# Spectral filtering, frequency-domain patch correlation and local convolution on images

A Trainium2 kernel in raw Bass, and a series of changes to it. Each change is traced through the code, then its result is given.

`patch_correlate` runs sixteen steps `t`. The tensor engine's `project` fills `acc` from split weights, `transform` takes the split projections into `freq`, and `back` turns the products in `pf` into `o_ps`. The scalar engine evacuates `acc` and `freq[0]`, the vector engine forms `pf` and copies `o_ps` into `store`, and GpSimd makes the low parts with `rest` and adds `store` into `sums`. Each engine has its own instruction order, and inside the block only counting semaphores such as `src_low`, `pf_ready`, `o_done` and `o_out` order one engine against another. Earlier, `build_filters` writes filter taps arranged by lag to `scratch["filters"]`, and `convolve` multiplies them with shifted copies of the spectrum rows.

## The inputs

The reference program's inputs, by name, type and shape:

~~~text
x: float32 [4, 128, 128, 16]
L0_conv_h0: float32 [16, 16, 1, 1]
L0_conv_numerators: float32 [4, 16, 16, 8, 8]
L0_conv_denumerator: float32 [16, 16, 8, 8]
L1_conv_Wq: float32 [8, 8, 16, 4096]
L1_conv_bq: float32 [4096]
L1_conv_Wk: float32 [8, 8, 16, 4096]
L1_conv_bk: float32 [4096]
L1_conv_Wv: float32 [8, 8, 16, 4096]
L1_conv_bv: float32 [4096]
L1_conv_ln_scale: float32 [16]
L1_conv_ln_bias: float32 [16]
L1_conv_Wout: float32 [8, 8, 64, 1024]
L1_conv_bout: float32 [1024]
L2_conv_filters: float32 [3, 3, 16, 16]
L2_conv_bias: float32 [16]
L3_conv_h0: float32 [16, 16, 1, 1]
L3_conv_numerators: float32 [4, 16, 16, 8, 8]
L3_conv_denumerator: float32 [16, 16, 8, 8]
~~~

## The kernel

This version passes the check below. Parts that the changes do not touch are left out, as marked.

~~~python
from contextlib import ExitStack
import numpy as np
import concourse.bass as bass
from concourse import mybir
ALU = mybir.AluOpType
ACT = mybir.ActivationFunctionType
AX = mybir.AxisListType
F32 = mybir.dt.float32
def allocators(nc, ctx, prefix):
    sems = []
    def clear():
        nc.clear_and_free_semaphores(sems)
        nc.all_engine_barrier()
    ctx.callback(clear)
    def sb(name, shape, dt=F32):
        return ctx.enter_context(nc.sbuf_tensor(prefix + name, shape, dt))
    def ps(name, shape):
        return ctx.enter_context(nc.psum_tensor(prefix + name, shape, F32))
    def sem(name):
        sems.append(nc.alloc_semaphore(name=prefix + name))
        return sems[-1]
    return sb, ps, sem
L, FW, B, C = 128, 64, 4, 16
LAGS = 4
ROW = L + LAGS
def dft_tables():
    f64 = np.float64
    n = np.arange(L, dtype=f64)
    tau = 2 * np.pi
    p = np.repeat(np.arange(1, 9), 8).astype(f64)
    q = np.tile(np.arange(1, 9), 8).astype(f64)
    edge = [(a, b) for a in range(9) for b in range(9) if a == 0 or b == 0]
    taps = np.zeros((65, FW + 1, 2, L))
    for fw in range(FW + 1):
        ang = tau * (np.outer(p, n) + (q * fw)[:, None]) / L
        taps[:64, fw, 0], taps[:64, fw, 1] = np.cos(ang), -np.sin(ang)
        e = sum(np.exp(-1j * tau * (n * a + fw * b) / L) for a, b in edge)
        taps[64, fw, 0], taps[64, fw, 1] = e.real, e.imag
    ang = tau * np.outer(n, n) / L
    inv_h = np.stack([np.cos(ang), np.sin(ang), -np.sin(ang)], 1)[:, :, ::-1] / L
    s = np.arange(FW, dtype=f64)
    fwd = np.zeros((2, L, 2, FW))
    fwd[0, :, 0], fwd[0, :, 1] = np.cos(tau * np.outer(n, s) / L), -np.sin(tau * np.outer(n, s) / L)
    fwd[0, :, 1, 0] = (-1.0) ** n
    odd = tau * np.outer(n, 2 * s + 1) / (2 * L)
    fwd[1, :, 0], fwd[1, :, 1] = np.cos(odd), -np.sin(odd)
    back = np.zeros((2, FW, L))
    back[0], back[1] = 2 * np.cos(tau * np.outer(s, n) / L) / L, -2 * np.sin(tau * np.outer(s, n) / L) / L
    back[0, 0], back[1, 0] = 1.0 / L, (-1.0) ** n / L
    back = back.reshape(L, L)
    respread = np.zeros((L, 2, FW, 2))
    for c in range(2):
        for k in range(FW):
            respread[c * FW + k, 0, k, c] = 1.0
    respread[:, 1] = (back @ fwd[1].reshape(L, 2 * FW)).reshape(L, 2, FW).transpose(0, 2, 1)
    respread = respread.reshape(L, L // 4, 4, 2).transpose(0, 1, 3, 2)
    inv = np.zeros((2, FW, 2, L))
    for par in range(2):
        a = tau * np.outer(2 * s + par, n) / (2 * L)
        inv[0, :, par], inv[1, :, par] = np.cos(a) / L, -np.sin(a) / L
    inv[0, 0, 0] = 0.5 / L
    inv[1, 0, 0] = 0.5 * (-1.0) ** n / L
    return {
        "taps": taps.reshape(65, -1), "inv_h": inv_h.reshape(L, -1),
# ... lines 65 to 67 left out
def patch_tables():
    f64 = np.float64
    u, v = np.repeat(np.arange(8), 8), np.tile(np.arange(8), 8)
# ... lines 71 to 90 left out
GROUPS = L // 4
def split_high(eng, out, src):
    return eng.activation(out, src, ACT.Copy)
def split_low(eng, out, src, high):
    return eng.tensor_tensor(out, src, high.bitcast(F32), ALU.subtract)
def split_product(pe, out, w, x, first, last):
    pe.matmul(out, w[0], x[0], start=first, stop=False)
    pe.matmul(out, w[0], x[1], start=False, stop=False)
    return pe.matmul(out, w[1], x[0], start=False, stop=last)
def build_filters(nc, io, scratch, const):
    QUARTERS, PAIRS = 8, 64
    BLOCKS = [list(range(4 * n, 4 * n + 4)) for n in range(15)] + [[60, 61], [62, 63], [FW]]
    NB = len(BLOCKS)
    KB, PIECES = L // 8, 8
    with ExitStack() as ctx:
# ... lines 106 to 139 left out
        def table_load(eng, blk):
            fws = BLOCKS[blk]
            eng.dma_start(table[:, blk % 2, 0:len(fws)],
                          const["taps"][:, fws[0] * 2 * L:(fws[-1] + 1) * 2 * L]).then_inc(table_in[blk % 2], 16)
        @block.sync
        def _(sp):
            for layer in range(2):
                for ab_ in range(2):
                    src = io[("den", "num")[ab_] + str(layer)].rearrange("(t a) b p q -> t (a b) (p q)", t=2)
                    for t in range(2):
                        sp.dma_start(raw[:, layer * 4 + ab_ * 2 + t, :], src[t]).then_inc(raw_in, 16)
            sp.dma_start(ident[:], const["ident"]).then_inc(raw_in, 16)
            sp.dma_start(inv_h[:], const["inv_h"]).then_inc(consts_in, 16)
            sp.dma_start(respread_raw[:], const["respread"]).then_inc(consts_in, 16)
            for layer in range(2):
# ... lines 155 to 161 left out
            def store(q, jp, piece):
                if piece == 0:
                    for k in range(2):
                        sp.wait_ge(far_out[k], q * KB + 9 + 8 * jp)
                at = slice(GROUPS // PIECES * piece, GROUPS // PIECES * (piece + 1))
                sp.dma_start(scratch["filters"][at, :, q, jp].rearrange("g p n -> p g n"),
                             stage[:, jp, at].rearrange("p g m s k -> p g (m s k)")).then_inc(stored[jp], 16)
            def step(q):
                for blk in range(NB):
                    sp.wait_ge(ab_ready, q * NB + blk - 1)
                    table_load(sp, blk)
                    if 2 <= blk < 10 and not (isinstance(q, int) and q == 1):
                        store(q - 2, 1, blk - 2)
                    if blk >= 10:
                        store(q - 1, 0, blk - 10)
# ... lines 177 to 184 left out
        def transform_taps(q, blk):
# ... lines 186 to 189 left out
            for k in range(len(BLOCKS[blk])):
                for part in range(2):
                    mm = nc.tensor.matmul(ab[blk % 2][:, k, part], table[:, blk % 2, k, part],
                                          taps_ab[:, q], start=True, stop=True)
            mm.then_inc(ab_ready, 1)
        LAG_GROUPS, SLOT_UNITS = [range(0)] * NB, [range(0)] * NB
        for n in range(4):
# ... lines 197 to 201 left out
        def lag_tile(half, g):
            return lags[:, half, g // 4 % 2, :, 4 * (g % 4):4 * (g % 4) + 4, :].rearrange("p k i l -> p i k l")
        def to_lags(q, k, g):
# ... lines 205 to 207 left out
            for m in range(4):
# ... lines 209 to 214 left out
                mm = nc.tensor.matmul(hi, re, inv_h[:, 1], start=False, stop=True)
            mm.then_inc(mid_ready, 1)
        def to_slots(q, u):
            kb = u % KB
# ... lines 219 to 221 left out
            for j in range(2):
                mm = split_product(nc.tensor, far[u % 2][:, :, j], [lags[:, m, j, 2 * (KB - 1 - kb):2 * (KB - kb)].rearrange("p k i l -> p (k i l)") for m in range(2)],
                                   [respread[:, m] for m in range(2)], True, True)
            mm.then_inc(far_ready, 1)
        @block.tensor
        def _(pe):
# ... lines 228 to 234 left out
            def turn_back(q, k, blk):
                if blk == 1:
                    pe.wait_ge(spec_ready, q + 1)
                for g in LAG_GROUPS[blk]:
                    to_lags(q, k, g)
                for u in SLOT_UNITS[blk]:
                    to_slots(q, u)
            def step(q, k):
                for blk in range(NB):
                    transform_taps(q + 1, blk)
                    turn_back(q, k, blk)
# ... lines 246 to 265 left out
            def lags_out(q, g):
                if g % 8 == 0 and not (isinstance(q, int) and q == 0 and g == 0):
                    act.wait_ge(far_ready, q * 2 * KB + 2 * g)
                act.wait_ge(mid_ready, q * 16 + g + 1)
                split_high(nc.scalar, lag_tile(0, g), mid[g % 2][:].rearrange("p i (k l) -> p i k l", l=LAGS)).then_inc(lags_high, 1)
            def slots_out(q, u):
                jp, kb = u // KB, u % KB
                act.wait_ge(far_ready, q * 2 * KB + u + 1)
                if kb == 0 and not (isinstance(q, int) and q == 0):
                    act.wait_ge(stored[jp], 16 * PIECES * q)
                nc.scalar.activation(stage[:, jp, :, :, :, kb], far[u % 2][:].rearrange("p g j (c s) -> p g (j c) s", c=2),
                                     ACT.Copy).then_inc(far_out[u % 2], 1)
            for k in range(2):
                act.sem_inc(far_out[k], 1)
            def step(q):
                for blk in range(NB):
                    split_den(q + 1, blk)
                    for g in LAG_GROUPS[blk]:
                        lags_out(q, g)
                    for u in SLOT_UNITS[blk]:
                        slots_out(q, u)
# ... lines 287 to 299 left out
        def _(dve):
# ... lines 301 to 319 left out
            for layer in range(2):
                at = slice(4 * layer, 4 * layer + 4)
                nc.vector.tensor_tensor(taps_ab[:, at, 1], taps_ab[:, at, 1], h0_taps[:, at], ALU.add).then_inc(taps_ready, 1)
            dve.wait_ge(respread_split, 1)
            split_low(nc.vector, respread[:, 1], respread_raw[:], respread[:, 0]).then_inc(respread_split, 1)
# ... lines 325 to 335 left out
            def lags_rest(q, g):
                dve.wait_ge(lags_high, q * 16 + g + 1)
                split_low(nc.vector, lag_tile(1, g), mid[g % 2][:].rearrange("p i (k l) -> p i k l", l=LAGS), lag_tile(0, g)).then_inc(lags_low, 1)
            def step(q):
                for blk in range(NB):
                    quotient(q + 1, blk)
                    for g in LAG_GROUPS[blk]:
                        lags_rest(q, g)
# ... lines 344 to 351 left out
        def _(pool):
            def magnitude(q, blk):
                n, f, s = q * NB + blk, len(BLOCKS[blk]), blk % 2
                pool.wait_ge(den_ready, n + 1)
                if not (isinstance(q, int) and n < 2):
                    pool.wait_ge(rec_ready, n - 1)
                nc.gpsimd.tensor_tensor(mag[:, s, 0:f], sq[:, s, 0:f, 0], sq[:, s, 0:f, 1], ALU.add).then_inc(mag_ready, 1)
            def combine(q, k):
                magnitude(q, 0)
# ... lines 361 to 380 left out
                nc.gpsimd.tensor_tensor(spec[:, k, 0, :, 0], spec[:, k, 0, :, 0], nyq[:, 1], ALU.subtract)
                nc.gpsimd.tensor_tensor(spec[:, k, 1, :, 0], spec[:, k, 1, :, 0], nyq[:, 0], ALU.add).then_inc(spec_ready, 1)
            combine(0, 0)
            combine(1, 1)
# ... lines 385 to 387 left out
def spectrum(nc, image, source, scratch, const, tag):
    with ExitStack() as ctx:
# ... lines 390 to 430 left out
        def _(dve):
# ... lines 432 to 448 left out
            nc.vector.scalar_tensor_tensor(out=spread[:], in0=sample[:, :, :, 2], scalar=1.0 / 128, in1=dev[:],
                                           op0=ALU.mult, op1=ALU.add).then_inc(spread_ready, 1)
            dve.wait_ge(sum_ready, 2)
            nc.vector.tensor_reduce(var[:], tot[:].rearrange("p (n s) -> p n s", s=2), AX.X, ALU.add).then_inc(var_ready, 1)
            dve.wait_ge(std_ready, 1)
            nc.vector.reciprocal(rstd[:], std[:]).then_inc(rstd_ready, 1)
# ... lines 455 to 463 left out
        def _(act):
# ... lines 465 to 467 left out
            for u in range(2 * C):
                act.wait_ge(freq_ready, u + 1)
                if u >= 4:
                    act.wait_ge(stored[u % 4], 32 * (u // 4))
                nc.scalar.activation(rows[:, u % 4, :, LAGS:ROW], freq[u % 2][:], ACT.Copy).then_inc(rows_ready, 1)
        @block.tensor
        def _(pe):
            def turn_channel(i):
                if i >= 4:
                    pe.wait_ge(cols_ready, i - 3)
                for b in range(B):
                    mm = nc.tensor.transpose(turn[i % 4][:, b], image[:, b, :, i], ident[:])
                mm.then_inc(turn_ready, 1)
            pe.wait_ge(consts_in, 48)
            if source is not None:
# ... lines 483 to 487 left out
            nc.tensor.matmul(tot[:].rearrange("p (n s) -> p n s", s=2), average[:],
                             stats[:].rearrange("p n (s k) -> p n s k", k=3)[:, :, :, 1], start=True, stop=True).then_inc(sum_ready, 1)
            pe.wait_ge(mean_ready, 1)
            pe.wait_ge(spread_ready, 1)
            nc.tensor.matmul(tot[:], average[:], spread[:].rearrange("p n s -> p (n s)"), start=True, stop=True).then_inc(sum_ready, 1)
            for i in range(C):
                pe.wait_ge(cols_ready, i + 1)
                for par in range(2):
                    u = 2 * i + par
                    if u >= 2:
                        pe.wait_ge(rows_ready, u - 1)
                    nc.tensor.matmul(freq[par][:], fwd_w[:, par], cols[:, i], start=True, stop=True).then_inc(freq_ready, 1)
                if i + 4 < C:
                    turn_channel(i + 4)
def convolve(nc, layer, scratch, tag):
    KB, RING, HALVES = L // 8, 4, 2
    RUN = 4 * B * ROW - LAGS
    with ExitStack() as ctx:
# ... lines 506 to 516 left out
        def load(eng, g, k):
            eng.dma_start(filt[0:64, k].rearrange("p h j c n -> p h (j c n)"),
                          scratch["filters"][bass.ds(g, 1), :, 4 * layer:4 * layer + 4].rearrange("o (h p) q j n -> p (o h) (q j n)", h=HALVES)
                          ).then_inc(filt_in[k], 16)
            at = scratch["spectrum"].rearrange("c i s n -> (c i) (s n)")[:, bass.ds(4 * B * ROW * g, 4 * B * ROW)]
            eng.dma_start(shifted[:, k].rearrange("p s b h -> p (s b h)")[:, 0:RUN],
                          bass.AP(tensor=at.tensor, offset=at.offset + 1, ap=[[L * B * ROW, 2 * C], [1, LAGS], [1, RUN]])).then_inc(rows_in[k], 16)
        def block_of(k, lower, column, first):
            return filt[64 * lower:64 * lower + 64, k, :, :, column, KB * first:4 * KB].rearrange("p h j n -> p (h j) n")
        @block.sync
        def _(sp):
            for k in range(RING):
                load(sp, k, k)
            with sp.Fori(1, GROUPS // RING) as n:
                for k in range(RING):
                    sp.wait_ge(group_done, RING * (n - 1) + k + 1)
                    load(sp, RING * n + k, k)
        @block.tensor
        def _(pe):
            def groups(n):
                for k in range(RING):
# ... lines 538 to 545 left out
                    for kb in range(KB):
                        for h in (1, 0):
                            lag = 8 * kb + LAGS * (HALVES - 1 - h)
                            for s in range(4):
                                mm = nc.tensor.matmul(
                                    acc[k][32 * s:32 * s + 32, :, lag:L],
                                    filt[:, k, h, :, :, KB * s + kb].rearrange("p j c -> p (j c)"),
                                    shifted[:, k, s, :, 0:L - lag], start=lag == 0, stop=lag == L - LAGS)
                    mm.then_inc(group_done, 1)
            groups(0)
            with pe.Fori(1, GROUPS // RING) as n:
                groups(n)
        @block.vector
        def _(dve):
            def copy(n, k):
                dve.wait_ge(filt_in[k], 16 * (n + 1))
                first = isinstance(n, int) and n == 0 and k == 0
                nc.vector.tensor_copy(block_of(k, 1, 1, first), block_of(k, 0, 0, first)).then_inc(copied, 1)
            def drain(n, k):
                dve.wait_ge(group_done, RING * n + k + 1)
                if not isinstance(n, int):
                    dve.wait_ge(stored[k], 16 * n)
                nc.vector.tensor_copy(out[:, k], acc[k][:]).then_inc(acc_out[k], 1)
            def dc_and_nyquist():
                dve.wait_ge(filt_in[0], 16)
                nc.vector.tensor_copy(filt[64:128, 0, :, :, 1, 0:KB], filt[0:64, 0, :, :, 1, 0:KB]).then_inc(cleared, 1)
                nc.vector.memset(filt[64:128, 0, :, :, 0, 0:KB], 0.0)
                dve.wait_ge(cleared, 1)
                nc.vector.memset(filt[0:64, 0, :, :, 1, 0:KB], 0.0).then_inc(cleared, 1)
# ... lines 575 to 588 left out
        def _(act):
            def negate(n, k):
                act.wait_ge(filt_in[k], 16 * (n + 1))
                first = isinstance(n, int) and n == 0 and k == 0
                nc.scalar.activation(block_of(k, 1, 0, first), block_of(k, 0, 1, first), ACT.Copy, scale=-1.0).then_inc(negated, 1)
            def store(n, k):
                act.wait_ge(acc_out[k], n + 1)
                act.dma_start(scratch["products"][bass.ds(4 * (RING * n + k), 4)].rearrange("s j c n -> (s j c) n"),
                              out[:, k].rearrange("p b h -> p (b h)")).then_inc(stored[k], 16)
# ... lines 598 to 609 left out
def back_to_image(nc, image, out_dram, scratch, const, tag):
    QUARTERS = 4
    UNITS = [(quarter, b) for quarter in range(QUARTERS) for b in range(B)]
    with ExitStack() as ctx:
# ... lines 614 to 621 left out
        def _(sp):
            sp.dma_start(inv_w[:], const["inv_w"]).then_inc(consts_in, 16)
            for quarter in range(QUARTERS):
                for par in range(2):
                    for c in range(2):
                        sp.dma_start(prod[FW * c:FW * (c + 1), quarter, par].rearrange("p j b h -> p j (b h)"),
                                     scratch["products"][FW * par:FW * (par + 1), 4 * quarter:4 * quarter + 4, c]).then_inc(prod_in[quarter], 16)
        @block.tensor
        def _(pe):
            pe.wait_ge(consts_in, 16)
            for u, (quarter, b) in enumerate(UNITS):
# ... lines 633 to 636 left out
                for j in range(4):
                    for par in range(2):
                        mm = nc.tensor.matmul(img[u % 4][:, j], prod[:, quarter, par, j, b], inv_w[:, par],
                                              start=par == 0, stop=par == 1)
                mm.then_inc(done, 1)
        @block.vector
        def _(dve):
            for u, (quarter, b) in enumerate(UNITS):
                dve.wait_ge(done, u + 1)
                at = image[:, b, :, 4 * quarter:4 * quarter + 4]
                nc.vector.tensor_tensor(at, at, img[u % 4][:].rearrange("p j w -> p w j"), ALU.add).then_inc(added, 1)
        @block.scalar
        def _(act):
            if out_dram is not None:
                for b in range(B):
                    act.wait_ge(added, 4 * (QUARTERS - 1) + b + 1)
                    act.dma_start(out_dram[b], image[:, b]).then_inc(out_stored, 16)
                act.wait_ge(out_stored, 16 * B)
PATCHES = 1024
N = 512
def slabs(w):
    return w.rearrange("r s c (d n) -> d (s c) r n", d=8)
def moments_tensors(sb, ps):
    return (sb("average", [128, 128]), sb("eps", [128, 1]), sb("stats", [128, B, 8, 6]), sb("dev", [128, B, 16]),
            sb("spread", [128, B, 16]), sb("var", [128, B]), sb("std", [128, B]), ps("tot", [128, B, 16]))
def to_patches(nc, io, image, mean, rstd, raw, scratch, const, tag):
    with ExitStack() as ctx:
# ... lines 664 to 684 left out
        def _(pe):
            pe.wait_ge(ident_in, 16)
            for t in range(16):
                if t >= 4:
                    pe.wait_ge(moved, t - 3)
                for k in range(4):
                    b, ww = (4 * t + k) // 16, (4 * t + k) % 16
                    mm = nc.tensor.transpose(turn[t % 4][:, k], image[:, b, 8 * ww:8 * ww + 8, :].rearrange("h s c -> h (s c)"),
                                             ident[:])
                mm.then_inc(turned, 1)
            pe.wait_ge(average_in, 16)
            pe.wait_ge(stats_ready, 8 * B)
            nc.tensor.matmul(tot[:], average[:], sample[:, :, :, 1], start=True, stop=True).then_inc(sum_ready, 1)
            pe.wait_ge(step, 5)
            nc.tensor.matmul(tot[:], average[:], spread[:], start=True, stop=True).then_inc(sum_ready, 1)
        @block.scalar
        def _(act):
            for t in range(16):
                act.wait_ge(turned, t + 1)
                nc.scalar.activation(xt[:, :, 64 * t:64 * t + 64], turn[t % 4][:].rearrange("p k (h r) -> p r (k h)", r=8),
                                     ACT.Copy).then_inc(moved, 1)
            act.wait_ge(step, 6)
            nc.scalar.activation(std[:], var[:], ACT.Sqrt, bias=eps[:, 0:1]).then_inc(std_ready, 1)
        @block.vector
        def _(dve):
# ... lines 710 to 714 left out
            dve.wait_ge(sum_ready, 1)
            nc.vector.tensor_reduce(mean[:], tot[:], AX.X, ALU.add).then_inc(step, 1)
            dve.wait_ge(step, 2)
            nc.vector.tensor_tensor(dev[:], sample[:, :, :, 1], mean[:].unsqueeze(2).broadcast_to([128, B, 16]),
# ... lines 719 to 722 left out
            nc.vector.scalar_tensor_tensor(out=spread[:], in0=sample[:, :, :, 2], scalar=1.0 / 128, in1=dev[:],
                                           op0=ALU.mult, op1=ALU.add).then_inc(step, 1)
            dve.wait_ge(sum_ready, 2)
            nc.vector.tensor_reduce(var[:], tot[:], AX.X, ALU.add).then_inc(step, 1)
            dve.wait_ge(std_ready, 1)
            nc.vector.reciprocal(rstd[:], std[:]).then_inc(step, 1)
            dve.wait_ge(step, 7)
def patch_correlate(nc, io, half, x, mean, rstd, raw, store, sums, scratch, const, tag):
    with ExitStack() as ctx:
# ... lines 732 to 756 left out
        STEPS = 16
# ... lines 758 to 766 left out
                                 ).then_inc(bias_in, 16)
            sp.dma_start(gather[:], const["patch_back"]).then_inc(consts_in, 16)
            sp.wait_ge(x_low, 2)
            sp.dma_start(raw[1], w_dram[1][0]).then_inc(raw_in[1], 16)
            with sp.Fori(1, 8) as d:
                for n in range(2):
                    sp.wait_ge(low[n], 2 * d)
                    sp.dma_start(raw[n], w_dram[n][d]).then_inc(raw_in[n], 16)
        def slab(n, g):
            return raw[n].rearrange("p r (e h) -> p r h e", h=4)[:, :, 2 * g:2 * g + 2, :]
        @block.tensor
        def _(pe):
            def project(n, t, k):
                if n or not (isinstance(t, int) and t == 0):
                    pe.wait_ge(out[n], 2 * t + (k if n else k - 1))
                if k == 0:
                    pe.wait_ge(low[n], t + 1)
                for r in range(8):
                    mm = split_product(pe, acc[n][k][:], [w[n][:, m, r, k] for m in range(2)], [x[:, m, r] for m in range(2)],
                                       r == 0, r == 7)
                mm.then_inc(done[n], 1)
            def transform(n, t, k):
                pe.wait_ge(src_low, 4 * t + 2 * n + k + 1)
                pe.wait_ge(pf_ready if n else qf_out, 2 * t + k)
                for p, (a, b) in enumerate(((0, 0), (0, 1), (1, 0))):
                    for d in range(2):
                        dim = slice(64 * d, 64 * d + 64)
                        mm = pe.matmul(freq[n][d][:], to_freq[n][dim, a, d], src[n][dim, k, b], start=p == 0, stop=p == 2)
                mm.then_inc(kf_done if n else qf_done, 1)
            def back(t, k):
                pe.wait_ge(pf_ready, 2 * t + k + 1)
                pe.wait_ge(o_out, 2 * t + k)
                for d in range(2):
                    mm = pe.matmul(o_ps[64 * d:64 * d + 64], gather[:], pf[:, k, d], start=True, stop=True)
                mm.then_inc(o_done, 1)
            def step(t, first):
                project(0, t, 0)
                project(0, t, 1)
                transform(0, t, 0)
                if not first:
                    transform(1, t - 1, 1)
                project(1, t, 0)
                if not first:
                    back(t - 1, 0)
                project(1, t, 1)
                transform(0, t, 1)
                transform(1, t, 0)
                if not first:
                    back(t - 1, 1)
            pe.wait_ge(consts_in, 16)
            pe.wait_ge(consts_low, 2)
            pe.wait_ge(x_low, 2)
            step(0, True)
            step(1, False)
            with pe.Fori(1, 8) as d:
                step(2 * d, False)
                step(2 * d + 1, False)
            transform(1, STEPS - 1, 1)
            back(STEPS - 1, 0)
            back(STEPS - 1, 1)
        @block.scalar
        def _(act):
            def split(n, t, g):
                if n or t >= 2:
                    act.wait_ge(raw_in[n], 16 * (t // 2 + n))
                if t:
                    act.wait_ge(done[n], 2 * t)
                split_high(nc.scalar, w[n][:, 0], slab(n, g)).then_inc(high[n], 1)
            def evacuate(n, t, k):
                act.wait_ge(done[n], 2 * t + k + 1)
                if t:
                    if n:
                        act.wait_ge(kf_done, 2 * t + k - 1)
                    else:
                        act.wait_ge(qf_done, 2 * t + k - 1)
                at = 2 * (t % 2) + k
                nc.scalar.activation(src[n][:, k, 0], acc[n][k][:], ACT.Identity, bias=bias[n][:, t // 2, at:at + 1]
                                     ).then_inc(src_high, 1)
                act.wait_ge(src_low, 4 * t + 2 * n + k)
                nc.scalar.activation(whole[:], acc[n][k][:], ACT.Identity, bias=bias[n][:, t // 2, at:at + 1]).then_inc(out[n], 1)
            def spectrum_out(t, k):
                act.wait_ge(qf_done, 2 * t + k + 1)
                if t:
                    act.wait_ge(pf_ready, 2 * t + k - 1)
                for d in range(2):
                    op = nc.scalar.activation(qf[:, k, d], freq[0][d][:], ACT.Copy)
                op.then_inc(qf_out, 1)
            split(0, 0, 0)
            act.wait_ge(transforms_in, 32)
            for n in range(2):
                split_high(nc.scalar, to_freq[n][:, 0].rearrange("p d f -> p (d f)"), to_freq_raw[n]).then_inc(consts_high, 1)
            for b in range(2):
                act.wait_ge(scaled, b + 1)
                split_high(nc.scalar, x[:, 0, :, 256 * b:256 * b + 256], xs[:, :, 256 * b:256 * b + 256]).then_inc(x_high, 1)
            act.wait_ge(bias_in, 64)
            split(1, 0, 0)
            act.wait_ge(consts_low, 2)
            for t in range(STEPS):
                evacuate(0, t, 0)
                evacuate(0, t, 1)
                spectrum_out(t, 0)
                if t + 1 < STEPS:
                    split(0, t + 1, (t + 1) % 2)
                evacuate(1, t, 0)
                evacuate(1, t, 1)
                spectrum_out(t, 1)
                if t + 1 < STEPS:
                    split(1, t + 1, (t + 1) % 2)
        @block.vector
        def _(dve):
            def split(n, t, g):
                dve.wait_ge(high[n], t + 1)
                split_low(nc.vector, w[n][:, 1], slab(n, g), w[n][:, 0]).then_inc(low[n], 1)
            def product(t, k):
                dve.wait_ge(kf_done, 2 * t + k + 1)
                dve.wait_ge(qf_out, 2 * t + k + 1)
                for d in range(2):
                    op = nc.vector.tensor_tensor(pf[:, k, d], freq[1][d][:], qf[:, k, d], ALU.mult)
                op.then_inc(pf_ready, 1)
            def pixels_out(t, k, d, g):
                dve.wait_ge(o_done, 2 * t + k + 1)
                flat = store[:].rearrange("p h d n -> p (h d n)")
                at = dve.snap(d * N + (2 * g + k) * 8 * N)
                nc.vector.tensor_copy(flat[:, bass.ds(at, N)], o_ps[:]).then_inc(o_out, 1)
            def step(t, d, g, first, last):
                if not first:
                    product(t - 1, 1)
                    pixels_out(t - 1, 0, d - 1 if g == 0 else d, 1 - g)
                if not last:
                    split(0, t + 1, 1 - g)
                product(t, 0)
                if not first:
                    pixels_out(t - 1, 1, d - 1 if g == 0 else d, 1 - g)
                if not last:
                    split(1, t + 1, 1 - g)
            dve.memset(sums[:], 0.0).then_inc(sums_zero, 1)
            if half == 0:
                dve.wait_ge(x_in, 16)
            for b in range(2):
                at = slice(256 * b, 256 * b + 256)
                n = 2 * half + b
                nc.vector.tensor_scalar(xs[:, :, at], xs[:, :, at], mean[:, n:n + 1], rstd[:, n:n + 1],
                                        ALU.subtract, ALU.mult).then_inc(scaled, 1)
            for n in range(2):
                dve.wait_ge(consts_high, n + 1)
                split_low(nc.vector, to_freq[n][:, 1].rearrange("p d f -> p (d f)"), to_freq_raw[n],
                          to_freq[n][:, 0].rearrange("p d f -> p (d f)")).then_inc(consts_low, 1)
            for b in range(2):
                at = slice(256 * b, 256 * b + 256)
                dve.wait_ge(x_high, b + 1)
                split_low(nc.vector, x[:, 1, :, at], xs[:, :, at], x[:, 0, :, at]).then_inc(x_low, 1)
            split(1, 0, 0)
            step(0, 0, 0, True, False)
            step(1, 0, 1, False, False)
            with dve.Fori(1, 7) as d:
                step(2 * d, d, 0, False, False)
                step(2 * d + 1, d, 1, False, False)
            step(14, 7, 0, False, False)
            step(15, 7, 1, False, True)
            product(15, 1)
            pixels_out(15, 0, 7, 1)
            pixels_out(15, 1, 7, 1)
        @block.gpsimd
        def _(pool):
            def rest(t, n, k):
                pool.wait_ge(src_high, 4 * t + 2 * n + k + 1)
                pool.wait_ge(out[n], 2 * t + k + 1)
                split_low(nc.gpsimd, src[n][:, k, 1], whole[:], src[n][:, k, 0]).then_inc(src_low, 1)
            def add(t, d, head):
                pool.wait_ge(o_out, 2 * t + head % 2 + 1)
                pool.wait_ge(summed, 2 * t + head % 2 + 1)
                flat = store[:].rearrange("p h d n -> p (h d n)")
                at = pool.snap(d * N + head * 8 * N)
                nc.gpsimd.tensor_tensor(sums[:, head], sums[:, head], flat[:, bass.ds(at, N)], ALU.add).then_inc(summed, 1)
            def step(t, d, g, first):
                rest(t, 0, 0)
                rest(t, 0, 1)
                if not first:
                    add(t - 1, d if g else d - 1, 2 * (1 - g))
                rest(t, 1, 0)
                rest(t, 1, 1)
                if not first:
                    add(t - 1, d if g else d - 1, 2 * (1 - g) + 1)
            pool.wait_ge(high[0], 1)
            split_low(nc.gpsimd, w[0][:, 1], slab(0, 0), w[0][:, 0]).then_inc(low[0], 1)
            pool.wait_ge(sums_zero, 1)
            pool.sem_inc(summed, 1)
            step(0, 0, 0, True)
            step(1, 0, 1, False)
            with pool.Fori(1, 8) as d:
                step(2 * d, d, 0, False)
                step(2 * d + 1, d, 1, False)
            for k in range(2):
                add(STEPS - 1, 7, 2 + k)
def patch_norm(nc, io, store, sums, rstd, raw, const, tag):
    with ExitStack() as ctx:
        sb, ps, sem = allocators(nc, ctx, tag)
        over_dims = sb("over_dims", [128, 128])
        eps = sb("eps", [128, 1])
        square = sb("square", [128, 2, 2, N])
        std = sb("std", [128, 3, N])
        mean_ps = [ps(f"mean_ps{h}", [128, N]) for h in range(4)]
        var_ps = [ps(f"var_ps{h}", [128, N]) for h in range(4)]
        const_in, eps_set, mean_ready, centred = sem("const_in"), sem("eps_set"), sem("mean_ready"), sem("centred")
        squared, summed, std_ready, done = sem("squared"), sem("summed"), sem("std_ready"), sem("done")
        next_in = sem("next_in")
        block = ctx.enter_context(nc.Block())
        TILES = [(h, d) for h in range(4) for d in range(0, 8, 2)]
        @block.sync
        def _(sp):
            sp.dma_start(over_dims[:], const["over_dims"]).then_inc(const_in, 16)
            for k in range(2):
                sp.dma_start(raw[:, k], slabs(io["Wv"])[k]).then_inc(next_in, 16)
            sp.wait_ge(next_in, 32)
        @block.tensor
        def _(pe):
            pe.wait_ge(const_in, 16)
            for h in range(4):
                pe.matmul(mean_ps[h][:], over_dims[:], sums[:, h], start=True, stop=True).then_inc(mean_ready, 1)
            for t, (h, d) in enumerate(TILES):
                pe.wait_ge(squared, t + 1)
                for e in range(2):
                    mm = pe.matmul(var_ps[h][:], over_dims[:], square[:, t % 2, e], start=d + e == 0, stop=d + e == 7)
                mm.then_inc(summed, 1)
        @block.vector
        def _(dve):
            dve.memset(eps[:], 1e-6).then_inc(eps_set, 1)
            def inverse(h):
                dve.wait_ge(std_ready, h + 1)
                nc.vector.reciprocal(rstd[:, h], std[:, h]).then_inc(done, 1)
# ... lines 997 to 1005 left out
            def root(h):
                act.wait_ge(summed, 4 * h + 4)
                nc.scalar.activation(std[:, h] if h < 3 else rstd[:, h], var_ps[h][:], ACT.Sqrt, bias=eps[:, 0:1]
                                     ).then_inc(std_ready, 1)
# ... lines 1010 to 1017 left out
def patch_values(nc, io, x, store, rstd, raw, const, tag):
    with ExitStack() as ctx:
# ... lines 1020 to 1032 left out
        STEPS = 16
# ... lines 1034 to 1046 left out
        def slab(t):
            return raw[:, t // 2 % 2].rearrange("p r (e h) -> p r h e", h=4)[:, :, 2 * (t % 2):2 * (t % 2) + 2, :]
        @block.tensor
        def _(pe):
            with pe.Fori(0, 8) as d:
                for g in range(2):
                    pe.wait_ge(low, 2 * d + g + 1)
                    for k in range(2):
                        pe.wait_ge(used, 4 * d + 2 * g + k + 1)
                        for r in range(8):
                            mm = split_product(pe, v_ps[2 * g + k][:], [w[:, g, m, r, k] for m in range(2)],
                                               [x[:, m, r] for m in range(2)], r == 0, r == 7)
                        mm.then_inc(v_done, 1)
        @block.gpsimd
        def _(pool):
# ... lines 1062 to 1070 left out
            def split(t):
                if t >= 4:
                    act.wait_ge(raw_in[t // 2 % 2], 16 * (t // 4))
                if t >= 2:
                    act.wait_ge(v_done, 2 * t - 2)
                split_high(nc.scalar, w[:, t % 2, 0], slab(t)).then_inc(high, 1)
# ... lines 1077 to 1089 left out
        def _(dve):
            def split(t):
                dve.wait_ge(high, t + 1)
                split_low(nc.vector, w[:, t % 2, 1], slab(t), w[:, t % 2, 0]).then_inc(low, 1)
# ... lines 1094 to 1098 left out
            for t in range(32):
# ... lines 1100 to 1102 left out
                nc.vector.scalar_tensor_tensor(out=store[:, head, d], in0=v_ps[head][:], scalar=bv[:, d, head:head + 1],
                                               in1=affine[:, t % 2], op0=ALU.add, op1=ALU.mult).then_inc(used, 1)
                if t % 2 and t // 2 + 2 < STEPS:
                    split(t // 2 + 2)
def patch_project(nc, io, half, store, next_raw, scratch, const, tag):
    with ExitStack() as ctx:
# ... lines 1109 to 1121 left out
        TILES = [(d, h) for d in range(8) for h in range(4)]
        @block.sync
        def _(sp):
            def load(d, h):
                for e in range(2):
                    sp.dma_start(raw[64 * e:64 * e + 64, h % 2], w_dram[h, d, e]).then_inc(raw_in[h % 2], 16)
            def load_next(row):
                if half == 0:
                    sp.dma_start(next_raw[:, 0, row], slabs(io["Wq"])[0][:, row]).then_inc(next_in, 16)
                    sp.dma_start(next_raw[:, 1, row], scratch["patches"][1][:, row]).then_inc(next_in, 16)
# ... lines 1132 to 1162 left out
        def _(dve):
# ... lines 1164 to 1170 left out
            for r in range(8):
                dve.wait_ge(acc_done, r + 1)
                nc.vector.scalar_tensor_tensor(out=xt[:, r], in0=acc[r][:], scalar=bout[:, r:r + 1], in1=xt[:, r],
                                               op0=ALU.add, op1=ALU.add).then_inc(summed, 1)
        @block.tensor
        def _(pe):
            def tile(t, k, first, last):
                pe.wait_ge(low, t + 1)
                for r in range(8):
                    mm = split_product(pe, acc[r][:], [w[:, k, m, r].rearrange("p s c -> p (s c)") for m in range(2)],
                                       [u[:, k, m] for m in range(2)], first, last)
                    if last:
                        mm.then_inc(acc_done, 1)
                if not last:
                    mm.then_inc(done, 1)
            tile(0, 0, True, False)
            tile(1, 1, False, False)
# ... lines 1188 to 1192 left out
def local_conv(nc, io, image, scratch, const, tag):
    with ExitStack() as ctx:
# ... lines 1195 to 1230 left out
        def _(pool):
            pool.memset(band[:], 0.0)
            pool.memset(cross[:], 0.0).then_inc(zeroed, 1)
            pool.memset(padded[:, :, 0:18:17, :], 0.0).then_inc(border, 1)
            pool.wait_ge(border, 1)
            pool.memset(padded[:, :, :, 0:L + 2:L + 1], 0.0).then_inc(border, 1)
# ... lines 1237 to 1259 left out
        def _(pe):
            pe.wait_ge(average_in, 16)
            pe.wait_ge(stats_ready, 8 * B)
            nc.tensor.matmul(tot[:], average[:], sample[:, :, :, 1], start=True, stop=True).then_inc(sum_ready, 1)
            pe.wait_ge(step, 5)
            nc.tensor.matmul(tot[:], average[:], spread[:], start=True, stop=True).then_inc(sum_ready, 1)
            pe.wait_ge(border, 2)
            pe.wait_ge(w_in, 16 * 28)
            pe.wait_ge(ident_in, 16)
            def turn_tile(t):
                pe.wait_ge(res_ready, t + 1)
                if t >= 3:
                    pe.wait_ge(moved, t - 2)
                for k in range(4):
                    mm = nc.tensor.transpose(turn[t % 3][:, k], res[:, t % 3, k], ident[:])
                mm.then_inc(turned, 1)
            for t in range(16):
                b, w4 = t // 4, t % 4
# ... lines 1278 to 1283 left out
                if w4 == 0:
                    pe.wait_ge(edge_in[b], 16 * 6)
                nc.tensor.matmul(acc[t % 3][:], cross[:], edge[:, b, 4 * w4:4 * w4 + 4], start=False, stop=True).then_inc(acc_done, 1)
                if t >= 1:
                    turn_tile(t - 1)
# ... lines 1289 to 1324 left out
def build(nc, io, const, out):
    scratch = {
        "filters": nc.dram_tensor("filters_dram", (GROUPS, 128, 8, 2, 256), F32, kind="Internal").ap(),
        "spectrum": nc.dram_tensor("spectrum_dram", (2, C, L, B * ROW), F32, kind="Internal").ap(),
        "products": nc.dram_tensor("products_dram", (L, C, 2, B * L), F32, kind="Internal").ap(),
        "patches": nc.dram_tensor("patches_dram", (2, 128, 8, N), F32, kind="Internal").ap(),
    }
    build_filters(nc, io, scratch, const)
    with nc.sbuf_tensor("mean1", [128, B], F32) as mean, nc.sbuf_tensor("rstd1", [128, B], F32) as rstd:
        with nc.sbuf_tensor("raw_weights", [128, 2, 8, 512], F32) as raw:
            with nc.sbuf_tensor("image0", [128, B, L, C], F32) as image:
# ... lines 1336 to 1341 left out
    with nc.sbuf_tensor("image1", [128, B, L, C], F32) as image:
# ... lines 1343 to 1346 left out
def patch_mixer(nc, io, half, mean, rstd, raw, scratch, const):
    with nc.sbuf_tensor(f"xn{half}", [128, 2, 8, N], R32) as x, nc.sbuf_tensor(f"store{half}", [128, 4, 8, N], F32) as store:
        with nc.sbuf_tensor(f"sums{half}", [128, 4, N], F32) as sums:
            patch_correlate(nc, io, half, x, mean, rstd, raw, store, sums, scratch, const, f"q{half}_")
            with nc.sbuf_tensor(f"rstds{half}", [128, 4, N], F32) as rstds:
# ... lines 1352 to 1354 left out
INPUTS = {
# ... lines 1356 to 1361 left out
def kernel(**inputs):
# ... lines 1363 to 1368 left out
    for name, short in INPUTS.items():
        a = _np.ascontiguousarray(inputs[name])
        arrays[f"in_{name}"] = a
        io[short] = nc.dram_tensor(f"in_{name}", a.shape, _mybir.dt.from_np(a.dtype), kind="ExternalInput").ap()
    for layer in range(2):
        io[f"num{layer}"] = io[f"num{layer}"][0]
    for name, table in {**dft_tables(), **patch_tables()}.items():
        a = _np.ascontiguousarray(table.astype(_np.float32))
        arrays[f"const_{name}"] = a
        const[name] = nc.dram_tensor(f"const_{name}", a.shape, _mybir.dt.float32, kind="ExternalInput").ap()
    out = nc.dram_tensor("out_dram", (4, 128, 128, 16), _mybir.dt.float32, kind="ExternalOutput").ap()
# ... lines 1380 to 1383 left out
~~~

## The check

Each version is built for the chip and then run in the instruction-level simulator with its race detector on. The run must end, and the outputs must be finite and agree with the reference within bounds. A version can fail by a data race (a PSUM bank conflict among them), a semaphore race, a deadlock, NaN or inf, wrong values, a read of memory that it has not written, or a refusal by the build. The simulator fills memory that was never written with NaN and refuses most reads of bytes that still belong to an earlier tile.

## Change 1, to the kernel above

~~~diff
--- before.py
+++ after.py
@@ -892,6 +892,7 @@
                 if not first:
                     product(t - 1, 1)
                     pixels_out(t - 1, 0, d - 1 if g == 0 else d, 1 - g)
+                    pixels_out(t - 1, 1, d - 1 if g == 0 else d, 1 - g)
                 if not last:
                     split(0, t + 1, 1 - g)
                 product(t, 0)
~~~

The change adds a call of `pixels_out(t - 1, 1, ...)` right after `pixels_out(t - 1, 0, ...)` in the vector engine's `step`, and keeps the existing call after `product(t, 0)`. Two things are to be checked: whether the `o_out` increments per step match the thresholds that `back` and `add` wait for, and whether `back(t - 1, 1)` can complete before `product(t, 0)` is issued.

Each step after the first now raises `o_out` three times, while `back` waits for `2 * t + k` and `add` for `2 * t + head % 2 + 1`. After step 1 it stands at 3, which `back(1, 1)` and the first `add` for t = 1 take for `pixels_out(1, 0)`; both run in step 2. `back(0, 1)` follows `transform(1, 1, 0)`, which needs `pf_ready` 2 and `src_low` 7. `rest(1, 1, 0)` gives 7 after an `add` needing `o_out` 1, so `back(0, 1)` completes without `product(1, 0)`.

Still in step 1, the call after `product(1, 0)` writes the slice of `store` that the added call wrote, `at` being `8 * N` both times. Between them the vector engine waits on `high[0]`, `kf_done` and `qf_out`; `kf_done` 3 leads through `rest(1, 1, 0)` to `o_out` 1 only. The waiters for `o_out` 2 are the second `add`, behind `rest(1, 1, 1)`, and `back(1, 0)`, in step 2.

The Trainium skill's "VectorE: DVE Perf Modes" says the drain is no visibility fence, so the two writes race. Both carry one `back` result, so the drifted count is the fault that can change values.

Verdict: it fails with a data race.

Result: the version failed with a data race.

~~~text
RaceCondition: Single-core race (core 0)
WRITE(store0) without proper synchronization with prior op WRITE(store0) which is DVE instruction #985, but this WRITE is only synchronized with DVE instructions through #984.
Prior Instruction I-9105 : DVE TensorCopy wait:S[q0_o_done]>=2 out=[dt.float32@store0_set+4096:[[16384, 128], [1, 512]]] in=[dt.float32@q0_o_ps_set:[[512, 128], [1, 512]]]  update:S[q0_o_out]++1
Current Instruction I-9113 : DVE TensorCopy wait:S[q0_o_done]>=2 out=[dt.float32@store0_set+4096:[[16384, 128], [1, 512]]] in=[dt.float32@q0_o_ps_set:[[512, 128], [1, 512]]]  update:S[q0_o_out]++1
~~~

## Change 2, to the kernel above

This one passes the check and is taken as given; a later change starts from it.

~~~diff
--- before.py
+++ after.py
@@ -788,10 +788,9 @@
             def transform(n, t, k):
                 pe.wait_ge(src_low, 4 * t + 2 * n + k + 1)
                 pe.wait_ge(pf_ready if n else qf_out, 2 * t + k)
-                for p, (a, b) in enumerate(((0, 0), (0, 1), (1, 0))):
-                    for d in range(2):
-                        dim = slice(64 * d, 64 * d + 64)
-                        mm = pe.matmul(freq[n][d][:], to_freq[n][dim, a, d], src[n][dim, k, b], start=p == 0, stop=p == 2)
+                for d in range(2):
+                    mm = split_product(pe, freq[n][d][:], [to_freq[n][:, m, d] for m in range(2)],
+                                       [src[n][:, k, m] for m in range(2)], True, True)
                 mm.then_inc(kf_done if n else qf_done, 1)
             def back(t, k):
                 pe.wait_ge(pf_ready, 2 * t + k + 1)
@@ -801,18 +800,18 @@
                 mm.then_inc(o_done, 1)
             def step(t, first):
                 project(0, t, 0)
-                project(0, t, 1)
-                transform(0, t, 0)
                 if not first:
                     transform(1, t - 1, 1)
-                project(1, t, 0)
+                project(0, t, 1)
                 if not first:
                     back(t - 1, 0)
-                project(1, t, 1)
+                transform(0, t, 0)
+                project(1, t, 0)
                 transform(0, t, 1)
-                transform(1, t, 0)
                 if not first:
                     back(t - 1, 1)
+                project(1, t, 1)
+                transform(1, t, 0)
             pe.wait_ge(consts_in, 16)
             pe.wait_ge(consts_low, 2)
             pe.wait_ge(x_low, 2)
~~~

## Change 3, on top of change 2

~~~diff
--- before.py
+++ after.py
@@ -867,8 +867,8 @@
                 if t + 1 < STEPS:
                     split(0, t + 1, (t + 1) % 2)
                 evacuate(1, t, 0)
+                spectrum_out(t, 1)
                 evacuate(1, t, 1)
-                spectrum_out(t, 1)
                 if t + 1 < STEPS:
                     split(1, t + 1, (t + 1) % 2)
         @block.vector
@@ -891,11 +891,10 @@
                 if not first:
                     product(t - 1, 1)
                     pixels_out(t - 1, 0, d - 1 if g == 0 else d, 1 - g)
+                    pixels_out(t - 1, 1, d - 1 if g == 0 else d, 1 - g)
                 if not last:
                     split(0, t + 1, 1 - g)
                 product(t, 0)
-                if not first:
-                    pixels_out(t - 1, 1, d - 1 if g == 0 else d, 1 - g)
                 if not last:
                     split(1, t + 1, 1 - g)
             dve.memset(sums[:], 0.0).then_inc(sums_zero, 1)
@@ -941,11 +940,10 @@
                 rest(t, 0, 0)
                 rest(t, 0, 1)
                 if not first:
-                    add(t - 1, d if g else d - 1, 2 * (1 - g))
+                    for k in range(2):
+                        add(t - 1, d if g else d - 1, 2 * (1 - g) + k)
                 rest(t, 1, 0)
                 rest(t, 1, 1)
-                if not first:
-                    add(t - 1, d if g else d - 1, 2 * (1 - g) + 1)
             pool.wait_ge(high[0], 1)
             split_low(nc.gpsimd, w[0][:, 1], slab(0, 0), w[0][:, 0]).then_inc(low[0], 1)
             pool.wait_ge(sums_zero, 1)
~~~

The change moves `spectrum_out(t, 1)` ahead of `evacuate(1, t, 1)`, and issues both `pixels_out` calls before `product(t, 0)` and both `add` calls before `rest(t, 1, 0)`. Two things are to be checked: whether the tensor engine reaches `back(t - 1, 1)` without needing work queued behind `pixels_out(t - 1, 1)` or the second `add`, and whether `transform(0, t, 1)` can finish without `evacuate(1, t, 1)`.

Behind `pixels_out(t - 1, 1)` the vector queue now holds `split(0, t + 1, 1 - g)`, `product(t, 0)` and `split(1, t + 1, 1 - g)`, which raise `low[0]` and `low[1]` to t + 2 and `pf_ready` to 2t + 1. Behind the second `add` stand `rest(t, 1, 0)` and `rest(t, 1, 1)`, which raise `src_low` to 4t + 3 and 4t + 4. In step `t` the tensor calls up to `back(t - 1, 1)` ask for no more than `low[n]` t + 1, `pf_ready` 2t, `src_low` 4t + 2 and `o_out` 2t - 1, the last from `pixels_out(t - 1, 0)`. So `o_done` reaches 2t, the copy and the second `add` run, and `rest(t, 1, 0)` is released for `transform(1, t, 0)`.

`transform(0, t, 1)` reads what `evacuate(0, t, 1)` and `rest(t, 0, 1)` write, and needs `qf_out` 2t + 1 from `spectrum_out(t, 0)`; all are issued before `evacuate(1, t, 1)`. It gives `spectrum_out(t, 1)` its `qf_done` 2t + 2; the other wait there, `pf_ready` 2t, is met by `product(t - 1, 1)`, which is ahead of both copies. Then `project(1, t, 1)`, whose `out[1]` 2t + 1 came from `evacuate(1, t, 0)`, feeds `evacuate(1, t, 1)`. No wait closes a circle.

Verdict: it passes the check.

Result: the version passed the check.

## Change 4, to the kernel above

~~~diff
--- before.py
+++ after.py
@@ -37,7 +37,8 @@
         e = sum(np.exp(-1j * tau * (n * a + fw * b) / L) for a, b in edge)
         taps[64, fw, 0], taps[64, fw, 1] = e.real, e.imag
     ang = tau * np.outer(n, n) / L
-    inv_h = np.stack([np.cos(ang), np.sin(ang), -np.sin(ang)], 1)[:, :, ::-1] / L
+    lag_order = [8 * (15 - k) + 2 * (3 - l) + phase for k in range(16) for phase in range(2) for l in range(4)]
+    inv_h = np.stack([np.cos(ang), np.sin(ang), -np.sin(ang)], 1)[:, :, lag_order] / L
     s = np.arange(FW, dtype=f64)
     fwd = np.zeros((2, L, 2, FW))
     fwd[0, :, 0], fwd[0, :, 1] = np.cos(tau * np.outer(n, s) / L), -np.sin(tau * np.outer(n, s) / L)
~~~

The change replaces the reversed lag order of the columns of `inv_h` with `lag_order`, which splits each block of eight lags into even and odd phases of four. Two things are to be checked: whether the lag order that reaches `scratch["filters"]` matches the shifts that `load` puts in `shifted` and the `lag` offsets in `convolve`, and whether `lag_order` names each of the `L` lags exactly once.

The columns of `inv_h` become the columns of `mid`, read as `p i (k l)` with `l=LAGS`. `to_slots` takes `2 * (KB - 1 - kb):2 * (KB - kb)`, so unit `kb` gets the eight columns from 8 * (15 - kb) on, four for half h = 0 and four for h = 1. In `load`, `shifted` starts at `at.offset + 1` and steps `[1, LAGS]`; the signal starts at column `LAGS` of a row, so slot l adds a delay of 3 - l. With `lag = 8 * kb + LAGS * (HALVES - 1 - h)`, half 0 meets delays 8kb + 7, 6, 5, 4 and half 1 meets 8kb + 3, 2, 1, 0.

Under `lag_order` half 0 carries taps 8kb + 6, 4, 2, 0 and half 1 carries 8kb + 7, 5, 3, 1. None of the eight agrees with its delay; tap 0, for example, is applied at delay 4.

`8 * (15 - k)` gives sixteen bases, and `2 * (3 - l) + phase` gives 0 to 7 once each, so all 128 lags occur exactly once. Shapes stay legal and no tap is lost, yet each is multiplied with the wrong sample, and the filtered image is wrong.

Verdict: it gives wrong values.

Result: the version gave wrong values.

~~~text
output 0 (4, 128, 128, 16): relative error 1.363e+00 (under 2e-2 is asked for); farthest at (2, 121, 122, 3): -46.63077163696289 for 89.86996459960938
~~~
